# A change to a kernel

A Trainium2 kernel in raw Bass. Each change is traced through the code before it is run; then its result is given, and at the end why.

## The inputs

From the reference program:

~~~python
kernel_name = 'mk_xattn_ffn_d2_seqx_r4_218cd8'
~~~

The reference program's inputs, by name, type and shape:

~~~text
x: float32 [4, 1024, 256]
ctx_1024: float32 [4, 77, 256]
mask_SxS2_bk1: bool [1024, 77]
L0_xattn_W_q: float32 [256, 256]
L0_xattn_b_q: float32 [256]
L0_xattn_W_k: float32 [256, 256]
L0_xattn_b_k: float32 [256]
L0_xattn_W_v: float32 [256, 256]
L0_xattn_b_v: float32 [256]
L0_xattn_W_o: float32 [256, 256]
L0_xattn_b_o: float32 [256]
L0_ffn_Wg: float32 [256, 32]
L0_ffn_W1: float32 [32, 256, 128]
L0_ffn_W2: float32 [32, 128, 256]
L0_ffn_W3: float32 [32, 256, 128]
L0_ffn_Ws1: float32 [256, 256]
L0_ffn_Ws2: float32 [256, 256]
L0_ffn_Ws3: float32 [256, 256]
L1_xattn_Wq: float32 [256, 256]
L1_xattn_bq: float32 [256]
L1_xattn_Wk: float32 [256, 256]
L1_xattn_bk: float32 [256]
L1_xattn_Wv: float32 [256, 256]
L1_xattn_bv: float32 [256]
L1_xattn_We: float32 [256, 256]
L1_xattn_be: float32 [256]
L1_ffn_k0: bool [512, 1024]
L1_ffn_k1: bool [1024, 1024]
L1_ffn_k2: bool [1024, 256]
L1_ffn_s0: float32 []
L1_ffn_s1: float32 []
L1_ffn_s2: float32 []
~~~

## The kernel

This version passes the check below. Parts that the changes do not touch are left out, as marked.

~~~python
import math
from contextlib import ExitStack
import concourse.bass as bass
from concourse import mybir
F32, F32R = mybir.dt.float32, mybir.dt.float32r
BF16, F16 = mybir.dt.bfloat16, mybir.dt.float16
I32, U32, U8 = mybir.dt.int32, mybir.dt.uint32, mybir.dt.uint8
ALU = mybir.AluOpType
ACT = mybir.ActivationFunctionType
X_AXIS = mybir.AxisListType.X
ds = bass.ds
P = 128
BATCH, SEQ, D = 4, 1024, 256
KC = D // P
TOKENS = BATCH * SEQ
TILES = TOKENS // P
MT = 4
MACROS = TILES // MT
MW = MT * P
# ... lines 20 to 23 left out
GROUP = P // GROUPS
# ... lines 25 to 32 left out
EXPERTS, TOPK, HID = 32, 4, 128
CAP = 4 * TOKENS * TOPK // EXPERTS
ETILES = TOKENS * TOPK // P + EXPERTS
AHEAD = 8
REGION = CAP + P
SLOTS = EXPERTS * REGION
ROW = D + 3 * TOPK
# ... lines 40 to 42 left out
GATED_EARLY, SCATTERED_EARLY, TURNED_EARLY = 6, 4, 7
CUT = 10
# ... lines 45 to 47 left out
HALF = AHEAD // 2
LOADS = 8
PAIRS = TILES // 2
PW = 2 * P
FIRST = 3
# ... lines 53 to 58 left out
SECOND_LOAD = 84
# ... lines 60 to 62 left out
FEAT = 1024
FC = FEAT // P
# ... lines 65 to 67 left out
def every(eng, n, body, width=2):
# ... lines 69 to 79 left out
class Steps:
    def __init__(self, eng, sem, per=0):
        self.eng, self.sem, self.per, self.base, self.n = eng, sem, per, 0, 0
# ... lines 83 to 85 left out
    def done(self, ins):
        self.n += 1
        ins.then_inc(self.sem, 1)
        self.eng.wait_ge(self.sem, self.base + self.n)
def build(nc, a, out):
# ... lines 91 to 93 left out
    def sem(name):
        n_sem[0] += 1
        in_use.append(nc.alloc_semaphore(f"{name}_{n_sem[0]}"))
        return in_use[-1]
# ... lines 98 to 110 left out
    x_rows = nc.dram_tensor("x_rows", (SLOTS + P, ROW), F32, kind="Internal").ap()
    y_rows = nc.dram_tensor("y_rows", (TOKENS * TOPK, D), F32, kind="Internal").ap()
    X = always("X", [P, TILES, D])
    ident = always("ident", [P, P])
# ... lines 115 to 117 left out
    before = always("before", [P, P], BF16)
# ... lines 119 to 138 left out
    b0_flat, b1_flat, b2_flat = (b[:].rearrange("p c n -> p (c n)").bitcast(F32) for b in (B0, B1, B2))
    class Norm:
        def __init__(self, st, sem=sem):
# ... lines 142 to 145 left out
            self.summed, self.var_ready, self.var_eps, self.rstd_ready, self.held = (
                sem(n) for n in ("stats_summed", "var_ready", "var_eps", "rstd_ready", "held"))
# ... lines 148 to 168 left out
    def turn(pe, XN, psX):
        for c in range(KC):
            for t in range(MT):
                last = pe.transpose(psX[:, c, t * P:(t + 1) * P], XN[:, t, c * P:(c + 1) * P], ident[:])
# ... lines 173 to 177 left out
    def columns(sp, dst, row, loaded):
        turned = row.rearrange("(r o w) -> r w o", r=GROUPS, o=KC)
        with nc.allow_non_contiguous_dma(reason="one value of a bias to each partition"):
            for r in range(GROUPS):
                sp.dma_start(dst[r * GROUP:(r + 1) * GROUP, :], turned[r]).then_inc(loaded, 16)
# ... lines 183 to 193 left out
    class KeysValues:
        def __init__(self, st, carve, w, psK, psE):
# ... lines 196 to 209 left out
            self.k_in, self.v_in, self.bv_in, self.rows_in, self.k_ready, self.k_done, self.k_out, self.v_done, self.v_out = (
                sem(s) for s in ("k_in", "v_in", "bv_in", "bk_in", "k_ready", "k_done", "k_out", "v_done", "v_out"))
            self.v_stored, self.v_back, self.vs_blank, self.placed, self.v1_out, self.finished = (
                sem(s) for s in ("v_stored", "v_back", "vs_blank", "v_placed", "v1_out", "v_finished"))
            self.v_topped, self.v_turned, self.v_paired, self.v_spread, self.v_scaled, self.own_s = (
                sem(s) for s in ("v_topped", "v_turned", "v_paired", "v_spread", "v_scaled", "kv_own"))
# ... lines 216 to 267 left out
        def blanks(self, eng):
            eng.memset(self.VS[:, :, :, HD:VW], 1.0).then_inc(self.vs_blank, 1)
            eng.memset(KB[:, :, :, :, KEYS:KEYW], 0.0)
        def place_keys(self, eng):
            for o in range(KC):
                eng.wait_ge(self.k_out, o + 1)
                for b in range(BATCH):
                    eng.tensor_tensor(
                        KB[:, b, o, :, 0:KEYS], self.KT[:, o, b].unsqueeze(1).to_broadcast([P, 2, KEYS]),
                        side_of_row[:].unsqueeze(2).to_broadcast([P, 2, KEYS]), ALU.mult)
        def place_values(self, eng):
            eng.wait_ge(self.v_back, 16 * BATCH)
            for c in range(PCH):
                last = eng.tensor_tensor(
                    self.VC[:, :, 3 * c:3 * c + 3], self.VR[:, :, c].unsqueeze(2).to_broadcast([P, BATCH, 3, VW]),
                    head_of_pair[:, c, HEAD0[c]:HEAD0[c] + 3].unsqueeze(1).unsqueeze(3).to_broadcast(
                        [P, BATCH, 3, VW]), ALU.mult)
            last.then_inc(self.placed, 1)
# ... lines 286 to 292 left out
        def turn_top(self, pe):
            pe.wait_ge(self.v_topped, 1)
            pe.transpose(self.psE[0:1, 0:KEYS], self.v_top[:], ident[0:KEYS, 0:KEYS]).then_inc(self.v_turned, 1)
# ... lines 296 to 327 left out
    class Queries:
        def __init__(self, st, w):
# ... lines 330 to 336 left out
            self.psX = [banks(st, "psX", [P, KC, MW]) for _ in range(2)]
            self.psQ = banks(st, "psQ", [P, KC, MW])
            self.q_in, self.bias_in, self.wq_ready = (sem(s) for s in ("q_in", "bias_in", "wq_ready"))
            self.shift_ready, self.xn_ready, self.turned, self.x_out, self.q_done, self.q_out = (
                sem(s) for s in ("shift_ready", "xn_ready", "turned", "x_out", "q_done", "q_out"))
# ... lines 342 to 369 left out
        def high(self, act, m):
# ... lines 371 to 373 left out
            act.activation(self.XT[m % 2][:], self.psX[m % 2][:], ACT.Copy).then_inc(self.x_out, 1)
# ... lines 375 to 381 left out
        def turn_in(self, pe, m):
# ... lines 383 to 385 left out
            turn(pe, self.XN[m % 2], self.psX[m % 2]).then_inc(self.turned, 1)
# ... lines 387 to 397 left out
    def front(w):
# ... lines 399 to 406 left out
        kv = KeysValues(st, lambda n, s: space(st, n, s)[:], w, [psK[:, 0], psK[:, 1]], psK[:, 0])
        ctx_in, mask_in, cleared, consts, ident_ready, zeroed, ctx_turned, ctx_out, side_ready = (sem(s) for s in (
            "ctx_in", "mask_in", "cleared", "consts", "ident_ready", "zeroed", "ctx_turned", "ctx_out", "side_ready"))
        x_in = [sem("x_in") for _ in range(MACROS)]
        x_flat = a["x"].rearrange("b s d -> (b s) d")
        with nc.Block() as block:
            @block.sync
            def _(sp):
# ... lines 415 to 419 left out
                kv.load(sp)
                q.load(sp)
                for m in range(1, MACROS):
# ... lines 423 to 427 left out
                kv.store(sp)
                sp.dma_start(x_rows[SLOTS:SLOTS + P, :], zero_row[:, 0:ROW]).then_inc(cleared, 16)
                sp.wait_ge(cleared, 32)
                kv.fetch(sp)
            @block.gpsimd
            def _(pool):
                ready = Steps(pool, consts)
                ready.done(pool.memset(ones[:], 1.0))
                pool.affine_select(out=ident[:], in_=ones[:], compare_op=ALU.is_equal, fill=0.0, base=0,
# ... lines 437 to 458 left out
                q.power(pool, 0)
                kv.blanks(pool)
                q.power(pool, 1)
                q.power(pool, 2)
                pool.wait_ge(side_ready, 1)
# ... lines 464 to 471 stand in the diff
                dve.tensor_reduce(side_of_row[:], head_of_row[:].rearrange("p (r j) -> p j r", j=2), X_AXIS,
                                  ALU.add).then_inc(side_ready, 1)
                def stats(m):
                    dve.wait_ge(x_in[m], 16)
                    q.stats(dve, m)
                stats(0)
                stats(1)
                for m in range(MACROS):
                    if m + 2 < MACROS:
                        stats(m + 2)
                    if m == 0:
# ... lines 483 to 486 left out
                        dve.tensor_scalar(minus_ident[:], ident[:], -1.0, None, ALU.mult)
                    if m == 0:
                        kv.values_out(dve)
                        kv.top(dve)
                    if m == 2:
                        kv.power(dve)
                    if m == 3:
                        kv.scale(dve)
# ... lines 495 to 497 left out
                    if m == 6:
                        kv.low(dve)
            @block.scalar
            def _(act):
# ... lines 502 to 506 left out
                kv.permute(act)
                q.apply(act, 0)
                kv.keys_out(act)
                q.high(act, 0)
                q.weights_high(act)
                q.apply(act, 1)
                for m in range(MACROS):
                    if m + 1 < MACROS:
                        q.high(act, m + 1)
# ... lines 516 to 522 stand in the diff
                pe.wait_ge(ident_ready, 1)
                pe.wait_ge(ctx_in, 16)
                for c in range(KC):
                    for b in range(BATCH):
                        last = pe.transpose(q.psQ[:, c, b * P:b * P + KEYS], ctx[:, b, c * P:(c + 1) * P],
                                            ident[0:KEYS, 0:KEYS])
                    last.then_inc(ctx_turned, 1)
                pe.wait_ge(ctx_out, KC)
                kv.keys(pe)
                q.turn_in(pe, 0)
                kv.values(pe)
                for m in range(MACROS):
                    if m + 1 < MACROS:
                        q.turn_in(pe, m + 1)
                    if m == 2:
                        kv.turn_top(pe)
                    if m == 3:
                        kv.spread(pe)
# ... lines 541 to 547 left out
    def fetch_first(sp, fetched):
        for p in range(FIRST):
            sp.dma_start(first_rows(p), outputs_of(p)).then_inc(fetched[p], 16)
    class Feed:
        def __init__(self, st, w, fetched):
# ... lines 553 to 561 left out
            self.fetched = fetched + [sem("fetched") for _ in range(GBUFS)]
            self.q_in, self.bias_in, self.wq_ready = (sem(s) for s in ("q_in", "bias_in", "wq_ready"))
            self.halved, self.paired, self.summed, self.sum_own = (sem(s) for s in ("halved", "paired", "summed", "sum_own"))
            self.stats_out, self.var_ready, self.var_eps, self.rstd_ready, self.shift_ready = (
                sem(s) for s in ("stats_out", "var_ready", "var_eps", "rstd_ready", "shift_ready"))
            self.xn_ready, self.turned, self.x_out, self.q_done, self.q_out = (
                sem(s) for s in ("xn_ready", "turned", "x_out", "q_done", "q_out"))
        def due(self, t, k, first):
            p, rest = divmod(t - k, 2)
            return [p] if rest == 0 and first <= p < PAIRS else []
        def rows(self, p):
            return first_rows(p) if p < FIRST else self.G[(p - FIRST) % GBUFS][:]
        def landed(self, eng, p):
            if p < FIRST:
                eng.wait_ge(self.fetched[p], 16)
            else:
                eng.wait_ge(self.fetched[FIRST + (p - FIRST) % GBUFS], 16 * ((p - FIRST) // GBUFS + 1))
# ... lines 579 to 581 left out
        def fetch(self, sp):
            for p in range(FIRST, PAIRS):
                if p - GBUFS >= FIRST:
                    sp.wait_ge(self.summed, p - GBUFS + 1)
                sp.dma_start(self.rows(p), outputs_of(p)).then_inc(self.fetched[FIRST + (p - FIRST) % GBUFS], 16)
        def halve(self, pool, p):
            self.landed(pool, p)
            g, n = self.rows(p), p - FRONT + 1
# ... lines 590 to 605 left out
        def add(self, dve, p):
            x, g = X[:, 2 * p:2 * p + 2, :], self.rows(p)
            if self.by_vector(p):
                self.landed(dve, p)
# ... lines 610 to 654 left out
        def turn(self, pe, p, dst):
            pe.wait_ge(self.xn_ready, p + 1)
            for c in range(KC):
                for i in range(2):
                    last = pe.transpose(dst[:, c, i * P:(i + 1) * P], self.XN[p % 2][:, i, c * P:(c + 1) * P], ident[:])
# ... lines 660 to 669 left out
    def attend(w, masked, clear_outputs, load_ahead, tail=None, gate=None, fetched=None):
        st = ExitStack()
        feed = Feed(st, w, fetched) if fetched else None
# ... lines 673 to 685 left out
        loaded, padded, scored, max_ready, shifted, expd, turned, hi_out, lo_out = (sem(s) for s in (
            "loaded", "padded", "scored", "max_ready", "shifted", "expd", "turned", "hi_out", "lo_out"))
        pv_done, rden_ready, normed, c_turned, c_out, y_done, added, biased, y_cleared, wo_scaled = (sem(s) for s in (
# ... lines 689 to 737 left out
        with nc.Block() as block:
            @block.sync
            def _(sp):
# ... lines 741 to 746 left out
                sp.dma_start(wo[:], w["wo"].rearrange("(c p) n -> p c n", p=P)).then_inc(loaded, 16)
                sp.dma_start(bo[:], w["bo"].rearrange("(o n) -> o n", o=1).to_broadcast([P, D])).then_inc(loaded, 16)
# ... lines 749 to 760 left out
            def _(pool):
# ... lines 762 to 768 left out
                if feed:
                    for p in range(PAIRS + 1):
                        if p < PAIRS:
                            feed.power(pool, p)
                        if p == 1:
                            pool.wait_ge(loaded, 32)
# ... lines 775 to 780 left out
                else:
                    pool.wait_ge(loaded, 32)
# ... lines 783 to 805 left out
            def _(dve):
# ... lines 807 to 879 left out
                dve.wait_ge(loaded, 32)
# ... lines 881 to 946 left out
            def _(pe):
                def scores(t, u):
# ... lines 949 to 958 left out
                    for c in range(KC):
                        for r in range(GROUPS):
                            rows = slice(r * GROUP, (r + 1) * GROUP)
                            last = pe.matmul(psS[:, r, c * 2 * KEYW:(c + 1) * 2 * KEYW], QT[rows, c, t * P:(t + 1) * P],
                                             KB[rows, b, c].rearrange("p j k -> p (j k)"), start=c == 0 and not masked,
# ... lines 964 to 973 left out
                def turn_probs(t, u, g):
# ... lines 975 to 978 left out
                    for c in range(lo, hi):
                        last = pe.transpose(piece(t, g)[:, c - lo], flat[:, c * P:(c + 1) * P], ident[:])
# ... lines 981 to 994 left out
                def turn_context(t, u):
# ... lines 996 to 998 left out
                    for c in range(KC):
                        last = pe.transpose(psM[:, c * P:(c + 1) * P],
                                            CX[u][:].rearrange("p h v -> p (h v)")[:, c * P:(c + 1) * P], ident[:])
# ... lines 1002 to 1066 left out
        st.close()
    class Gate:
        def __init__(self, st):
            def keep(n):
                return nc.alloc_semaphore(f"gate_{n}")
# ... lines 1072 to 1077 stand in the diff
            self.wg = in_b2("wg", [P, KC, EXPERTS])
            self.dl, self.el = (in_b2(n, [P, MT, EXPERTS]) for n in ("dl", "el"))
            self.mx, self.sm, self.rs = (in_b2(n, [P, MT]) for n in ("mx", "sm", "rs"))
            self.top = in_b2("top", [P, MT, 8])
            self.idx = in_b2("idx", [P, MT, 8], U32)
# ... lines 1083 to 1108 left out
        def all_rows(self, sp):
            sp.wait_ge(self.tails_st, 16 * EXPERTS)
            for b in range(ROWBUFS):
                sp.wait_ge(self.scattered[b], SCATTERS * len(range(b, MACROS, ROWBUFS)))
        def recycled(self, eng, m):
            if m >= ROWBUFS:
                eng.wait_ge(self.scattered[m % ROWBUFS], SCATTERS * (m // ROWBUFS))
# ... lines 1116 to 1131 left out
        def scatter(self, pool, m, lo, hi, in_step):
# ... lines 1133 to 1135 left out
            for i in range(lo, hi):
                in_step(i)
                pool.indirect_dma_start(
                    x_rows[:, :], bass.IndirectOffsetOnAxis(ap=self.slot_s[m % ROWBUFS][:, i:i + 1], axis=0),
                    self.rows[m % ROWBUFS][:, i // TOPK, :], None, bounds_check=SLOTS - 1, oob_is_err=False,
                ).then_inc(self.scattered[m % ROWBUFS], 16)
        def apply(self, act, m, h):
            u = m % 2
            act.wait_ge(self.off_ready, m + 1)
            if h == 0:
                self.recycled(act, m)
                act.activation(self.rows[m % ROWBUFS][:, :, D + TOPK:D + 2 * TOPK], pair_id[:, m * MT:(m + 1) * MT, :], ACT.Copy)
            for i in (2 * h, 2 * h + 1):
                last = act.activation(self.rows[m % ROWBUFS][:, i:i + 1, 0:D], X[:, m * MT + i:m * MT + i + 1, :], ACT.Identity,
# ... lines 1150 to 1158 left out
        def tops(self, act, m):
            act.wait_ge(self.topped, m + 1)
            for t in range(MT):
                last = act.activation(self.rows[m % ROWBUFS][:, t, D + 2 * TOPK:], self.top[:, t, 0:TOPK], ACT.Identity,
                                      scale=self.rs[:, t:t + 1])
            last.then_inc(self.top_out, 1)
        def turn(self, pe, m, h, dst):
            pe.wait_ge(self.xn_ready, 2 * m + h + 1)
            for c in range(KC):
                for i in range(2):
                    last = pe.transpose(dst[:, c, i * P:(i + 1) * P],
                                        self.rows[m % ROWBUFS][:, 2 * h + i, c * P:(c + 1) * P], ident[:])
# ... lines 1171 to 1215 left out
        def index(self, dve, m):
# ... lines 1217 to 1221 left out
            self.own.done(dve.tensor_scalar(self.rows[m % ROWBUFS][:, :, D:D + TOPK], self.idx[:, :, 0:TOPK], 1.0, None, ALU.add))
        def mark(self, dve, m):
            self.own.done(dve.tensor_tensor(
                self.hot, self.rows[m % ROWBUFS][:, :, D:D + TOPK].unsqueeze(3).to_broadcast([P, MT, TOPK, EXPERTS]),
# ... lines 1226 to 1228 left out
        def place(self, dve, m):
# ... lines 1230 to 1236 left out
            self.own.done(dve.scalar_tensor_tensor(out=self.pos, in0=self.pen, scalar=float(4 * SLOTS), in1=self.pos,
# ... lines 1238 to 1244 left out
    class Tail:
        def __init__(self, norm, XN, name):
            self.norm, self.XN = norm, XN
            self.xn_ready, self.turned = sem(f"{name}_xn_ready"), sem(f"{name}_turned")
        def join(self, added, psS):
            self.added, self.psX = added, psS[:, 0:KC, :]
# ... lines 1251 to 1262 left out
        def turn_first(self, pe):
            pe.wait_ge(self.xn_ready, 1)
            turn(pe, self.XN, self.psX).then_inc(self.turned, 1)
    class LastTail(Tail):
        def __init__(self, norm, XN, XH, XL):
            super().__init__(norm, XN, "last")
            self.XH, self.XL = XH, XL
            self.x_hi, self.x_lo = sem("first_x_hi"), sem("first_x_lo")
        def vector(self, dve, t):
            self.statistics(dve, t)
            if t == 0:
                dve.wait_ge(self.x_hi, 1)
                dve.tensor_tensor(self.XL, self.psX, self.XH, ALU.subtract).then_inc(self.x_lo, 1)
        def scalar(self, act, t):
            if t == -1:
                act.wait_ge(self.turned, 1)
                act.activation(self.XH, self.psX, ACT.Copy).then_inc(self.x_hi, 1)
# ... lines 1280 to 1286 stand in the diff
        w1, w3 = gate.w1, b0_flat[:, 0:KC * SHID].rearrange("p (c n) -> p c n", c=KC)
        spread = gate.prod.rearrange("p t k e -> p (t k e)").rearrange("p (k u j) -> p k u j", k=2, u=2)
        tails_f, ntile = gate.tails_f, gate.ntile
        tails = space(st, "tails", [P, EXPERTS], I32)
        nt_i = [space(st, "nt_i", [P, EXPERTS], I32) for _ in range(2)]
# ... lines 1292 to 1294 left out
        psX = banks(st, "psX", [P, KC, MW])
# ... lines 1296 to 1298 left out
        psL = psX[:, 0, 0:MT * EXPERTS].rearrange("p (t e) -> p t e", e=EXPERTS)
        gate.psC = psR[:, 0:(MT + 1) * EXPERTS].rearrange("p (t e) -> p t e", e=EXPERTS)
# ... lines 1301 to 1303 left out
        homes = dict(wk=early, wv=early, WK=early, KT=early, VS=late, VR=late, VC=third, bk=late,
                     bv=carver(plan_all[:].rearrange("p k j -> p (k j)").bitcast(F32)))
        kv = KeysValues(st, lambda n, s: homes[n](n, s), next_w, [psX[:, 0], psX[:, 1]],
                        psR[:, 384:512])
        h_done, silu_s, hs_s, z_done, z_added, w2_in, plan_s, plan_spread, plan_read, w3_in = (
            sem(s) for s in ("h_done", "silu", "hs", "z_done", "z_added", "w2_in", "plan_ready", "plan_spread", "plan_read", "w3_in"))
        tails_s, tails_st = sem("tails_ready"), gate.tails_st
        own_s, plan_own = sem("own"), sem("plan_own")
        GATED = list(range(GATED_EARLY, MACROS))
# ... lines 1313 to 1315 left out
        with nc.Block() as block:
            @block.sync
            def _(sp):
                sp.dma_start(w3, a["ws3"].rearrange("(c p) n -> p c n", p=P)).then_inc(w3_in, 16)
                sp.dma_start(w2[:], a["ws2"].rearrange("(c p) n -> p c n", p=P)).then_inc(w2_in, 16)
                kv.load(sp)
                kv.store(sp)
                kv.fetch(sp)
                def down(m):
                    sp.wait_ge(h_done, (m + 1) * 2 * KC)
                    load_down(sp, 2 * m, 2)
                    load_down(sp, EXPERTS // 2 + 2 * m, 2)
# ... lines 1328 to 1330 left out
                regs = [sp.alloc_register(f"tail_{n}") for n in range(LOADS)]
                for e in range(0, EXPERTS, LOADS):
                    sp.reg_load(regs, tails[0:1, e:e + LOADS])
                    for n in range(LOADS):
                        row = sp.snap(regs[n], min_val=(e + n) * REGION, max_val=(e + n) * REGION + CAP)
# ... lines 1336 to 1341 stand in the diff
                def in_step(n):
                    b, j = divmod(n - 3, STEPS)
                    if n < 3:
                        return
                    if j in (0, 1, 4, 5):
                        pool.wait_ge(h_done, min(4 * b + (1, 2, 0, 0, 3, 4)[j], 4 * MACROS))
                    elif j in (2, 3) and b:
                        pool.wait_ge(z_done, 2 * b + j - 3)
                gate.power(pool, MACROS - 1)
                for m in range(SCATTERED_EARLY, MACROS):
                    first = CUT if m == SCATTERED_EARLY else 0
                    gate.scatter(pool, m, first, MT * TOPK, lambda i: in_step((m - SCATTERED_EARLY) * MT * TOPK + i - CUT))
            @block.vector
            def _(dve):
                gate.own = Steps(dve, own_s)
                def plan():
                    own = Steps(dve, plan_own)
                    own.done(dve.scalar_tensor_tensor(out=counts[:], in0=expert_id[:], scalar=-float(REGION), in1=gate.base[:],
                                                      op0=ALU.mult, op1=ALU.add))
                    own.done(dve.tensor_scalar(tails_f, counts[:], float(CAP), None, ALU.min))
                    dve.scalar_tensor_tensor(out=tails[:], in0=expert_id[:], scalar=float(REGION), in1=tails_f,
                                             op0=ALU.mult, op1=ALU.add).then_inc(tails_s, 1)
                    own.done(dve.tensor_scalar(nt_i[0][:], counts[:], float(CAP), float(P - 1), ALU.min, ALU.add))
# ... lines 1365 to 1382 left out
                    own.done(dve.tensor_scalar(aj[:], aj[:], float(SLOTS), None, ALU.min))
                    for k, v in enumerate((ej, aj)):
                        for u in range(2):
                            last = dve.tensor_scalar(spread[:, k, u, :], ident[:], v[:, u:u + 1], None, ALU.mult)
                    last.then_inc(plan_s, 1)
                def plan_out():
                    dve.wait_ge(plan_spread, 1)
                    dve.wait_ge(kv.v_out, 2)
                    dve.tensor_copy(plan_all[:], psR[:].rearrange("p (k j) -> p k j", k=2))
                    dve.tensor_scalar(own_f[:], psR[:, 0:ETILES], 1.0, None, ALU.add).then_inc(plan_read, 1)
# ... lines 1393 to 1398 left out
                def add_shared(m):
                    for h in range(2):
                        dve.wait_ge(z_done, m * 2 + h + 1)
                        x = X[:, ds(m * MT + 2 * h, 2), :]
                        dve.tensor_tensor(x, x, psZ[h][:], ALU.add).then_inc(z_added, 1)
                def body(b):
# ... lines 1405 to 1409 left out
                    if b == KEYS_AT + 2:
                        kv.values_out(dve)
                    if b == PLAN_AT + 1:
                        plan_out()
                    if b == TOP_AT:
                        kv.power(dve)
                    if b == TOP_AT + 1:
                        kv.scale(dve)
# ... lines 1418 to 1426 left out
                    if b == KEYS_AT + 1:
                        kv.place_keys(dve)
                    if b == KEYS_AT + 2:
                        kv.top(dve)
                    if b == TOP_AT + 2:
                        kv.place_values(dve)
                    if b == TOP_AT + 3:
                        kv.low(dve)
                for b in range(MACROS):
                    body(b)
                add_shared(MACROS - 1)
            @block.scalar
            def _(act):
# ... lines 1440 to 1444 left out
                def rest_out(m):
                    act.wait_ge(gate.turned, 2 * m + 2)
                    act.activation(QT[:, :, m * MW:(m + 1) * MW], psX[:], ACT.Copy).then_inc(gate.xt_out, 2)
                for m in range(TURNED_EARLY, MACROS):
                    for h in range(2):
                        gate.apply(act, m, h)
                for b in range(MACROS):
# ... lines 1452 to 1456 left out
                    if b == KEYS_AT:
                        kv.permute(act)
                    silu(b, 1)
                    if b + TURNED_EARLY < MACROS:
                        rest_out(b + TURNED_EARLY)
                    if b == KEYS_AT:
                        kv.keys_out(act)
                    if b == TOP_AT + 2:
                        kv.high(act)
            @block.tensor
            def _(pe):
                def up(m, o):
                    for j, (w, loaded) in enumerate(((w1, gate.w1_in), (w3, w3_in))):
                        if m == 0 and o == 0:
                            pe.wait_ge(loaded, 16)
# ... lines 1472 to 1480 left out
                def rest_in(m):
                    pe.wait_ge(gate.l_shift, GATED[m - TURNED_EARLY] + 1)
                    for h in range(2):
                        gate.turn(pe, m, h, psX[:, :, h * MW // 2:(h + 1) * MW // 2])
# ... lines 1485 to 1496 left out
                for b in range(MACROS):
# ... lines 1498 to 1504 left out
                    if b == TOP_AT:
                        pe.wait_ge(plan_read, 1)
                        kv.turn_top(pe)
                    if b == TOP_AT + 1:
                        kv.spread(pe)
                    up(b, 1)
                    if b == KEYS_AT + 1:
                        kv.values(pe)
                    if b + TURNED_EARLY < MACROS:
# ... lines 1514 to 1519 left out
                        pe.wait_ge(plan_s, 1)
                        pe.matmul(psR[:], ones[:], spread.rearrange("p k u j -> p (k u j)"), start=True,
                                  stop=True).then_inc(plan_spread, 1)
                    if b == KEYS_AT:
                        pe.wait_ge(gate.l_shift, MACROS)
# ... lines 1525 to 1531 stand in the diff
        both = [space(st, "both", [P, HALF, 2, TOPK]) for _ in range(2)]
        to_gate = [space(st, "to_gate", [P, HALF, 2]) for _ in range(2)]
        pair = [space(st, "pair", [P, HALF], I32) for _ in range(2)]
        XT = [space(st, "XT", [P, KC, P]) for _ in range(2)]
        SG = [space(st, "SG", [P, HID]) for _ in range(2)]
        HB = [space(st, "HB", [P, HID]) for _ in range(2)]
        HT = [space(st, "HT", [P, P]) for _ in range(2)]
        YB = [space(st, "YB", [P, D]) for _ in range(AHEAD)]
        psX = [banks(st, "psX", [P, KC, P]) for _ in range(2)]
        psH = [banks(st, "psH", [P, 2 * HID]) for _ in range(2)]
        psT = [banks(st, "psT", [P, P]) for _ in range(2)]
# ... lines 1543 to 1549 stand in the diff
        w2 = W2.rearrange("p e n -> p (e n)")
        binary.place(st)
        with nc.Block() as block:
            @block.sync
            def _(sp):
                regs = [sp.alloc_register(f"first_row_{n}") for n in range(AHEAD)]
                def fetch(j, u, g):
# ... lines 1557 to 1573 stand in the diff
            @block.gpsimd
            def _(pool):
                def body(j, u, g):
                    pool.wait_ge(y_out, j + 1)
                    pool.indirect_dma_start(
                        y_rows[:, :], bass.IndirectOffsetOnAxis(ap=pair[u // HALF][:, u % HALF:u % HALF + 1], axis=0),
                        YB[u][:], None, bounds_check=TOKENS * TOPK - 1, oob_is_err=False).then_inc(stored[u], 16)
                for j in range(ETILES):
                    body(j, j % AHEAD, j // AHEAD)
            @block.scalar
            def _(act):
                def turned_out(j, v):
# ... lines 1586 to 1588 left out
                    act.activation(XT[v][:], psX[v][:], ACT.Copy).then_inc(xt_out, 1)
                turned_out(0, 0)
                turned_out(1, 1)
                def body(j, u, g):
# ... lines 1593 to 1596 left out
                    if not from_end(j, ETILES, 2):
                        turned_out(j + 2, u % 2)
                    if j in CONVERT_AT:
                        binary.convert(act, CONVERT_AT.index(j))
                for j in range(ETILES):
                    body(j, j % AHEAD, j // AHEAD)
            @block.vector
# ... lines 1604 to 1610 stand in the diff
                    own.done(dve.tensor_tensor(mine[h][:], rows[:, :, D:D + TOPK],
                                               own_f[:, ds(j, HALF)].unsqueeze(2).to_broadcast([P, HALF, TOPK]),
                                               ALU.is_equal))
                    own.done(dve.tensor_tensor(both[h][:], rows[:, :, D + TOPK:].rearrange("p t (b k) -> p t b k", b=2),
                                               mine[h][:].unsqueeze(2).to_broadcast([P, HALF, 2, TOPK]), ALU.mult))
                    own.done(dve.tensor_reduce(to_gate[h][:], both[h][:], X_AXIS, ALU.add))
                    if not below(j, AHEAD):
                        for i in range(HALF):
                            dve.wait_ge(stored[h * HALF + i], g * 16)
                    own.done(dve.tensor_scalar(pair[h][:], to_gate[h][:, :, 0], NOWHERE, None, ALU.add))
                    dve.sem_inc(met, 1)
                def y_store(j, u, g):
                    dve.wait_ge(y_done, j + 1)
                    if g is not None:
                        dve.wait_ge(stored[u], g * 16)
                    dve.tensor_scalar(YB[u][:], psY[u % 2][:], to_gate[u // HALF][:, u % HALF, 1:2], None,
                                      ALU.mult).then_inc(y_out, 1)
                def body(j, u, g):
                    if u % HALF == 2:
                        meta(j - 2, u // HALF, g)
# ... lines 1631 to 1640 left out
                    if not below(j, 2):
                        y_store(j - 2, (u - 2) % AHEAD, None if below(j, AHEAD + 2) else (g if u >= 2 else g - 1))
                    if j == CONVERT_AT[0] - 2:
                        binary.lines(dve)
                    if j in SUBTRACT_AT:
                        binary.difference(dve, SUBTRACT_AT.index(j))
                for j in range(ETILES):
                    body(j, j % AHEAD, j // AHEAD)
                dve.wait_ge(h_turned, ETILES)
                dve.tensor_copy(HT[1][:], psT[1][:]).then_inc(ht_out, 1)
                for k in (2, 1):
                    y_store(ETILES - k, AHEAD - k, ETILES // AHEAD - 1)
            @block.tensor
            def _(pe):
                pe.wait_ge(w_loaded[0], w_loaded[1])
                def turn_x(j, u, g):
                    pe.wait_ge(gathered[u], g * 16 + 16)
# ... lines 1658 to 1664 stand in the diff
                    pe.reg_load(regs[j // EXPERT_LOADS % 2], plan_all[0:1, 0, j:j + EXPERT_LOADS])
                def expert(j):
                    return pe.snap(regs[j // EXPERT_LOADS % 2][j % EXPERT_LOADS], min_val=0, max_val=EXPERTS - 1)
                def up(j, v, e):
                    pe.wait_ge(xt_out, j + 1)
                    if not below(j, 2):
                        pe.wait_ge(h_out, j - 1)
                    for c in range(KC):
                        last = pe.matmul(psH[v][:], XT[v][:, c], w13[c][:, ds(e * (2 * HID), 2 * HID)],
                                         start=c == 0, stop=c == KC - 1)
                    last.then_inc(h_done, 1)
                def turn_h(j, v):
# ... lines 1677 to 1679 left out
                    pe.transpose(psT[v][:], HB[v][:], ident[:]).then_inc(h_turned, 1)
                def down(j, v, e):
# ... lines 1682 to 1684 left out
                    pe.matmul(psY[v][:], HT[v][:], w2[:, ds(e * D, D)], start=True, stop=True).then_inc(y_done, 1)
# ... lines 1686 to 1688 left out
                def body(j, u, g):
                    up(j, u % 2, expert(j))
                    if j % EXPERT_LOADS == LOAD_AT and j + EXPERT_LOADS < ETILES:
# ... lines 1692 to 1696 left out
                    if not from_end(j, ETILES, 2):
                        turn_x(j + 2, (u + 2) % AHEAD, g + 1 if u >= AHEAD - 2 else g)
                for j in range(ETILES):
                    body(j, j % AHEAD, j // AHEAD)
                turn_h(ETILES - 1, 1)
                down(ETILES - 2, 0, expert(ETILES - 2))
                down(ETILES - 1, 1, expert(ETILES - 1))
        st.close()
    class BinaryWeights:
        PIECE = FEAT // 2
        def place(self, st):
            self.k1 = space(st, "k1", [P, FC, FEAT], U8)
            flat = self.k1[:].rearrange("p c n -> p (c n)")
            self.k0 = flat[:, 0:2 * KC * FEAT].rearrange("p (c n) -> p c n", c=2 * KC)
            self.k2 = flat[:, 2 * KC * FEAT:2 * KC * FEAT + FC * D].rearrange("p (c n) -> p c n", c=FC)
            self.s3 = space(st, "s3", [P, 3])
            self.small = [space(st, n, [P, 3]) for n in ("negative", "positive", "sign", "twice", "size")]
            self.shrunk = space(st, "shrunk", [P, 2])
# ... lines 1715 to 1733 stand in the diff
            own.done(dve.tensor_scalar(neg[:], self.s3[:], 0.0, -1.0, ALU.is_lt, ALU.mult))
            own.done(dve.tensor_tensor(sign[:], pos[:], neg[:], ALU.add))
            own.done(dve.tensor_scalar(twice[:], sign[:], 2.0, None, ALU.mult))
            own.done(dve.tensor_tensor(size[:], self.s3[:], twice[:], ALU.mult))
            own.done(dve.tensor_tensor(scale[:], size[:, 0:1], size[:, 1:2], ALU.mult))
            own.done(dve.tensor_scalar(scale[:], scale[:], self.s3[:, 2:3], 1.0 / SHRINK, ALU.mult, ALU.mult))
            dve.tensor_scalar(self.shrunk[:, 0:1], twice[:, 1:2], SHRINK, None, ALU.mult)
            dve.tensor_scalar(self.shrunk[:, 1:2], sign[:, 1:2], -SHRINK, None, ALU.mult).then_inc(self.lines_s, 1)
# ... lines 1742 to 1748 stand in the diff
            if i == 0:
                act.wait_ge(self.lines_s, 1)
            if c < FC:
                act.activation(B1[:, c, n], self.k1[:, c, n], ACT.Identity, scale=self.shrunk[:, 0:1],
                               bias=self.shrunk[:, 1:2]).then_inc(self.w1_out, 1)
            elif c < FC + KC:
                c -= FC
                act.wait_ge(self.diff_s, i - 2 * FC + 1)
                act.activation(B0[:, c, n], B0[:, c, n], ACT.Copy, scale=self.small[3][:, 0:1])
            else:
                c = 2 * (i - 2 * (FC + KC))
                act.activation(B2[:, c:c + 2, :], self.k2[:, c:c + 2, :], ACT.Identity, scale=self.line[:, 0:1],
                               bias=self.line[:, 1:2])
    def ffn(norm, XN, XH, XL, W0, W1, W2, scale):
        st = ExitStack()
        H = [[space(st, "H", [P, FC, MW], F16) for _ in range(2)] for _ in range(2)]
        OUT = [space(st, "OUT", [P, MT, D]) for _ in range(2)]
        psX = banks(st, "psX", [P, KC, MW])
        psA = [banks(st, "psA", [P, MW]) for _ in range(4)]
        psB = banks(st, "psB", [P, MT, D])
        xn_ready, turned, x_hi, x_lo, done, hi, lo, summed, final = (sem(n) for n in (
            "xn_ready", "turned", "x_hi", "x_lo", "product_done", "high_out", "low_out", "out_summed", "final"))
        stored = [sem("stored") for _ in range(2)]
        G = 2 * FC
        TURN_AT, SPLIT_AT = 2, 4
        with nc.Block() as block:
            @block.gpsimd
            def _(pool):
                every(pool, MACROS, lambda m, u, g: None if below(m, 2) else norm.power(pool, m, u))
            @block.vector
            def _(dve):
                def split_low(m):
                    dve.wait_ge(x_hi, m + 1)
                    dve.tensor_tensor(XL[:], psX[:], XH[:], ALU.subtract).then_inc(x_lo, 1)
                def relu_low(m, layer, o):
                    k = layer * FC + o
# ... lines 1785 to 1787 left out
                def finish(m, u, g):
                    dve.wait_ge(summed, m + 1)
                    if g is not None:
                        dve.wait_ge(stored[u], g * 16)
                    dve.scalar_tensor_tensor(out=OUT[u][:], in0=psB[:], scalar=scale[:, 0:1],
                                             in1=X[:, ds(m * MT, MT), :], op0=ALU.mult, op1=ALU.add).then_inc(final, 1)
                dve.sem_inc(xn_ready, 1)
                dve.sem_inc(x_lo, 1)
                def body(m, u, g):
                    last = isinstance(m, int) and m == MACROS - 1
                    for o in range(FC):
# ... lines 1799 to 1804 left out
                    for o in range(FC):
# ... lines 1806 to 1808 left out
                        if o == SPLIT_AT and not from_end(m, MACROS, 2):
                            norm.stats(dve, m + 2, u)
                every(dve, MACROS, body)
                finish(MACROS - 1, 1, MACROS // 2 - 1)
            @block.scalar
            def _(act):
                def split_high(m):
                    act.wait_ge(turned, m + 1)
                    act.activation(XH[:], psX[:], ACT.Copy).then_inc(x_hi, 1)
                def relu_high(m, layer, o):
                    k = layer * FC + o
# ... lines 1820 to 1824 left out
                def body(m, u, g):
                    for o in range(FC):
                        relu_high(m, 0, o)
                    for o in range(FC):
                        relu_high(m, 1, o)
                        if o == SPLIT_AT and not (isinstance(m, int) and m == MACROS - 1):
                            split_high(m + 1)
                every(act, MACROS, body)
            @block.tensor
            def _(pe):
# ... lines 1835 to 1854 left out
                def turn_in(m):
# ... lines 1856 to 1858 left out
                    turn(pe, XN, psX).then_inc(turned, 1)
                def rows_out(m):
                    if not below(m, 1):
                        pe.wait_ge(final, m)
                    for t in range(MT):
                        n = 0
                        for c in range(FC):
                            if t == 0:
                                pe.wait_ge(lo, m * G + FC + c + 1)
                            for part in range(2):
                                last = pe.matmul(psB[:, t, :], H[1][part][:, c, t * P:(t + 1) * P], W2[:, c, :],
                                                 start=n == 0, stop=n == 2 * FC - 1)
# ... lines 1871 to 1873 left out
                def body(m, u, g):
                    for o in range(FC):
                        column(m, o, o, W0, (XH, XL), KC, lambda c: pe.wait_ge(x_lo, m + 1))
                    for o in range(FC):
                        column(m, FC + o, o, W1, H[0], FC, lambda c: pe.wait_ge(lo, m * G + c + 1) if c > FC - 4 else None)
                        if o == TURN_AT and not (isinstance(m, int) and m == MACROS - 1):
                            turn_in(m + 1)
                    rows_out(m)
                every(pe, MACROS, body)
            @block.sync
            def _(sp):
                def body(m, u, g):
                    sp.wait_ge(final, m + 1)
                    sp.sem_inc(norm.held, 1)
                    sp.dma_start(out_rows[ds(m * MW, MW), :].rearrange("(t p) d -> p t d", p=P),
                                 OUT[u][:]).then_inc(stored[u], 16)
                every(sp, MACROS, body)
                for u in range(2):
                    sp.wait_ge(stored[u], 16 * MACROS // 2)
        st.close()
    out_rows = out.rearrange("b s d -> (b s) d")
    with whole:
        names = ("wq", "bq", "wk", "bk", "wv", "bv", "wo", "bo")
        layer0, layer1 = ({k: a[f"l{n}_{k}"] for k in names} for n in range(2))
        front(layer0)
        moe = ExitStack()
        W13 = [space(moe, "W13", [P, EXPERTS, 2 * HID]) for _ in range(KC)]
        W2 = qt_flat.rearrange("p (e n) -> p e n", e=EXPERTS)
        counts = space(moe, "counts", [P, EXPERTS])
        plan_all = space(moe, "plan_all", [P, 2, 2 * P], I32)
        own_f = space(moe, "own_f", [P, ETILES])
        w_loaded = nc.alloc_semaphore("experts_weights_loaded")
        fetched = [nc.alloc_semaphore(f"first_outputs_{p}") for p in range(FIRST)]
        def load_up(sp):
            for c in range(KC):
                for j, n in enumerate(("w1", "w3")):
                    sp.dma_start(W13[c][:, :, j * HID:(j + 1) * HID],
                                 a[n][:, c * P:(c + 1) * P, :].rearrange("e p h -> p e h")).then_inc(w_loaded, 16)
        def load_down(sp, e, n):
            sp.dma_start(W2[:, e:e + n], a["w2"][e:e + n].rearrange("e h d -> h e d")).then_inc(w_loaded, 16)
        gating = ExitStack()
# ... lines 1915 to 1923 stand in the diff
        norm = Norm(last, lambda n: nc.alloc_semaphore(f"last_{n}"))
        XN = space(last, "XN", [P, MT, D])
        XH, XL = (space(last, n, [P, KC, MW], F16) for n in ("XH", "XL"))
        attend(layer1, False, False, None, LastTail(norm, XN[:], XH[:], XL[:]), fetched=fetched)
        retire()
        ffn(norm, XN, XH, XL, B0, B1, B2, scale)
        last.close()
_INS = {
# ... lines 1932 to 1938 left out
    "k0": "L1_ffn_k0", "k1": "L1_ffn_k1", "k2": "L1_ffn_k2",
# ... lines 1940 to 1958 left out
~~~

## The check

Each version is built for the chip and then run in the instruction-level simulator with its race detector on. The run must end, and the outputs must be finite and agree with the reference within bounds. A version can fail by a data race, a semaphore race, a deadlock, NaN or inf, wrong values, a read of memory that it has not written, or a refusal by the build. The simulator fills memory that was never written with NaN and refuses most reads of bytes that still belong to an earlier tile.

## Change 1, to the kernel above

~~~diff
--- before.py
+++ after.py
@@ -464,8 +464,7 @@
                 kv.place_keys(pool)
                 for m in range(3, MACROS):
                     q.power(pool, m)
-                    if m == 5:
-                        kv.place_values(pool)
+                kv.place_values(pool)
             @block.vector
             def _(dve):
                 dve.wait_ge(consts, 3)
@@ -516,7 +515,7 @@
                     if m + 2 < MACROS:
                         q.apply(act, m + 2)
                     q.out(act, m)
-                    if m == 5:
+                    if m == 6:
                         kv.high(act)
             @block.tensor
             def _(pe):
@@ -1072,6 +1071,7 @@
             in_b1, in_b2 = carver(b1_flat), carver(b2_flat)
             self.rows = [in_b1("rows", [P, MT, ROW]) for _ in range(ROWBUFS - 1)]
             self.rows.append(space(st, "rows", [P, MT, ROW])[:])
+            self.first = b1_flat[:, 0:AHEAD * ROW].rearrange("p (j d) -> p j d", j=AHEAD)
             self.prod = in_b1("prod", [P, MT, TOPK, EXPERTS])
             self.pos, self.pen = (in_b1(n, [P, MT, EXPERTS]) for n in ("pos", "pen"))
             self.tails_f, self.ntile = (in_b1(n, [P, EXPERTS]) for n in ("tails_f", "ntile"))
@@ -1280,7 +1280,7 @@
         def tensor(self, pe, t):
             if t == -1:
                 self.turn_first(pe)
-    def route(gate, counts, plan_all, own_f, next_w, load_down):
+    def route(gate, counts, plan_all, own_f, next_w, load_down, gathered):
         st = ExitStack()
         SG, HS = (space(st, n, [P, KC, MW]) for n in ("SG", "HS"))
         w2 = space(st, "w2", [P, KC, D])
@@ -1336,6 +1336,13 @@
                         sp.dma_start(x_rows[ds(row, P), :], zero_row[:, 0:ROW]).then_inc(tails_st, 16)
                 for m in range(PLAN_AT, MACROS):
                     down(m)
+                sp.wait_ge(plan_read, 1)
+                regs = [sp.alloc_register(f"first_tile_{u}") for u in range(AHEAD)]
+                sp.reg_load(regs, plan_all[0:1, 1, 0:AHEAD])
+                gate.all_rows(sp)
+                for u in range(AHEAD):
+                    row = sp.snap(regs[u], min_val=0, max_val=SLOTS)
+                    sp.dma_start(gate.first[:, u, :], x_rows[ds(row, P), :]).then_inc(gathered[u], 16)
             @block.gpsimd
             def _(pool):
                 kv.blanks(pool)
@@ -1525,7 +1532,7 @@
                         kv.keys(pe)
                 shared_out(MACROS - 1)
         st.close()
-    def experts(W13, W2, w_loaded, plan_all, own_f, binary, gate, fetched):
+    def experts(W13, W2, w_loaded, plan_all, own_f, binary, gate, fetched, gathered):
         st = ExitStack()
         XG = space(st, "XG", [P, AHEAD, ROW])
         mine = [space(st, "mine", [P, HALF, TOPK]) for _ in range(2)]
@@ -1543,7 +1550,7 @@
         psY = [banks(st, "psY", [P, D]) for _ in range(2)]
         turned, xt_out, h_done, silu_s, h_out, h_turned, ht_out, y_done, y_out = (sem(s) for s in (
             "turned", "xt_out", "h_done", "silu", "h_out", "h_turned", "ht_out", "y_done", "y_out"))
-        gathered, stored = ([sem(s) for _ in range(AHEAD)] for s in ("gathered", "stored"))
+        stored = [sem("stored") for _ in range(AHEAD)]
         met, meta_own = (sem(s) for s in ("met", "meta_own"))
         META_STEPS = 4
         w13 = [w[:].rearrange("p e n -> p (e n)") for w in W13]
@@ -1557,17 +1564,18 @@
                     if u == 0:
                         sp.reg_load(regs, plan_all[0:1, 1, j:j + AHEAD])
                     row = sp.snap(regs[u], min_val=0, max_val=SLOTS)
-                    if g:
+                    if g > 1:
                         sp.wait_ge(turned, j - AHEAD + 1)
                         sp.wait_ge(met, 2 * g + u // HALF - 1)
                     sp.dma_start(XG[:, u, :], x_rows[ds(row, P), :]).then_inc(gathered[u], 16)
-                gate.all_rows(sp)
-                for j in range(ETILES):
+                for j in range(AHEAD, ETILES):
                     fetch(j, j % AHEAD, j // AHEAD)
                     if j == AHEAD:
-                        binary.load_first(sp)
-                    if j == SECOND_LOAD:
-                        binary.load_second(sp)
+                        binary.load_scales(sp)
+                    if j - AHEAD - 1 in range(FC):
+                        binary.load_first(sp, j - AHEAD - 1)
+                    if j - SECOND_LOAD in range(3 * KC):
+                        binary.load_second(sp, j - SECOND_LOAD)
                 for u in range(AHEAD):
                     sp.wait_ge(stored[u], 16 * ETILES // AHEAD)
                 fetch_first(sp, fetched)
@@ -1604,7 +1612,7 @@
             def _(dve):
                 own = Steps(dve, meta_own, META_STEPS)
                 def meta(j, h, g):
-                    rows = XG[:, h * HALF:(h + 1) * HALF, :]
+                    rows = (XG if g else gate.first)[:, h * HALF:(h + 1) * HALF, :]
                     own.tile(2 * g + h)
                     for i in range(HALF):
                         dve.wait_ge(gathered[h * HALF + i], g * 16 + 16)
@@ -1658,7 +1666,7 @@
                     if not below(j, 2):
                         pe.wait_ge(xt_out, j - 1)
                     for c in range(KC):
-                        last = pe.transpose(psX[u % 2][:, c], XG[:, u, c * P:(c + 1) * P], ident[:])
+                        last = pe.transpose(psX[u % 2][:, c], (XG if g else gate.first)[:, u, c * P:(c + 1) * P], ident[:])
                     last.then_inc(turned, 1)
                 regs = [[pe.alloc_register(f"expert_{k}_{n}") for n in range(EXPERT_LOADS)] for k in range(2)]
                 def load_experts(j):
@@ -1715,19 +1723,25 @@
             self.line = space(st, "line", [P, 2])
             self.loaded, self.loaded_second, self.own_s, self.lines_s, self.diff_s, self.w1_out = (sem(s) for s in (
                 "binary_loaded", "binary_loaded_second", "binary_own", "lines_ready", "k0_difference", "w1_out"))
-        def load_first(self, sp):
+        def load_scales(self, sp):
             for n in range(3):
                 sp.dma_start(self.s3[:, n:n + 1], a[f"s{n}"].rearrange("(o n) -> o n", o=1).to_broadcast(
                     [P, 1])).then_inc(self.loaded, 16)
-            sp.dma_start(self.k1[:], a["k1"].rearrange("(c p) n -> p c n", p=P)).then_inc(self.loaded, 16)
-        def load_second(self, sp):
-            sp.wait_ge(self.w1_out, 2 * FC)
-            for k, n in ((self.k0, "k0"), (self.k2, "k2")):
-                sp.dma_start(k, a[n].rearrange("(c p) n -> p c n", p=P)).then_inc(self.loaded_second, 16)
+        def load_first(self, sp, c):
+            sp.dma_start(self.k1[:, c, :], a["k1"][c * P:(c + 1) * P, :]).then_inc(self.loaded, 16)
+        def load_second(self, sp, i):
+            if i == 0:
+                sp.wait_ge(self.w1_out, 2 * FC)
+            if i < 2 * KC:
+                sp.dma_start(self.k0[:, i, :], a["k0"][i * P:(i + 1) * P, :]).then_inc(self.loaded_second, 16)
+            else:
+                c, n = (i - 2 * KC) * FC // KC, FC // KC
+                sp.dma_start(self.k2[:, c:c + n, :], a["k2"][c * P:(c + n) * P, :].rearrange(
+                    "(c p) n -> p c n", p=P)).then_inc(self.loaded_second, 16)
         def lines(self, dve):
             neg, pos, sign, twice, size = self.small
             own = Steps(dve, self.own_s)
-            dve.wait_ge(self.loaded, 64)
+            dve.wait_ge(self.loaded, 16 * (3 + FC))
             dve.memset(self.line[:, 0:1], 2.0)
             dve.memset(self.line[:, 1:2], -1.0)
             dve.tensor_scalar(pos[:], self.s3[:], 0.0, None, ALU.is_gt)
@@ -1742,7 +1756,7 @@
         def difference(self, dve, i):
             c, n = i // 2, slice(i % 2 * self.PIECE, (i % 2 + 1) * self.PIECE)
             if i == 0:
-                dve.wait_ge(self.loaded_second, 32)
+                dve.wait_ge(self.loaded_second, 16 * 3 * KC)
             dve.tensor_tensor(B0[:, c, n], self.k0[:, c, n], self.k0[:, KC + c, n], ALU.subtract).then_inc(self.diff_s, 1)
         def convert(self, act, i):
             c, n = i // 2, slice(i % 2 * self.PIECE, (i % 2 + 1) * self.PIECE)
@@ -1915,9 +1929,10 @@
         gate = Gate(gating)
         attend(layer0, True, True, load_up, gate=gate)
         retire()
-        route(gate, counts, plan_all, own_f, layer1, load_down)
+        gathered = [sem("gathered") for _ in range(AHEAD)]
+        route(gate, counts, plan_all, own_f, layer1, load_down, gathered)
         gating.close()
-        experts(W13, W2, (w_loaded, 16 * (2 * KC + 2 * MACROS)), plan_all, own_f, BinaryWeights(), gate, fetched)
+        experts(W13, W2, (w_loaded, 16 * (2 * KC + 2 * MACROS)), plan_all, own_f, BinaryWeights(), gate, fetched, gathered)
         moe.close()
         retire()
         last = ExitStack()
~~~

### Trace

1. The hunks in order.
 - front, pool: `kv.place_values(pool)` moves from after `q.power(pool, 5)` to after `q.power(pool, 7)`. It reads VR and writes VC, and `placed` comes later.
 - front, scalar: `kv.high(act)` moves from m == 5 to m == 6.
 - Gate: new view `self.first` over `b1_flat[:, 0:AHEAD * ROW]`.
 - route: takes `gathered`. The sync engine waits `plan_read`, loads 8 registers, calls `gate.all_rows`, and issues 8 DMAs into `gate.first`.
 - experts: takes `gathered`. `stored` is allocated alone. `fetch` starts at j = 8, its wait is now under `if g > 1`, and `all_rows` is gone there.
 - Binary loads are split into 3 scales, 8 pieces of k1 and 6 pieces of k0/k2.
 - `meta` and `turn_x` read `gate.first` when g is 0.
 - Wait totals become `16 * (3 + FC)` and `16 * 3 * KC`.
 - Top level: `gathered` is allocated after `retire()` and passed to both functions.

2. Front. Does the later `place_values` close a cycle with `high` and `low`? The pool first finishes powers 3 to 7. The last one depends on `stats(7)`, which the vector engine issues at its m = 5. Scalar `high` now comes after `q.out(act, 6)`, and vector `low` comes in its m == 6 trip, after the vector work of trips 0 to 5. Nothing printed makes power 7 depend on `kv.low`. The bodies of `high` and `low` are left out. No cycle shows in the printed lines.

3. Bytes of `gate.first`. ROW = 256 + 12 = 268, and 8 * 268 = 2144 words. One rows buffer is 4 * 268 = 1072 words, so `first` spans two such buffers exactly, if the carver packs from 0. FC * FEAT two-byte elements give 8 * 1024 / 2 = 4096 words, so the view fits. Four rows buffers in B1 would not fit beside prod and the rest, but two or three would (3216 + 512 + 256 + 64 = 4048). With at least two there, `first` does not reach `prod`. ROWBUFS is left out.

4. Are the old rows still being read when the new DMAs write? `all_rows` waits `tails_st` at 16 * 32 and every `scattered[b]` at its total, so the scatters have read their rows and x_rows has landed. The PE turn reads and the vector `mark` reads precede the routing counts. Those counts precede `plan_s`, then `plan_spread`, then `plan_read`, and the sync engine waits on `plan_read`. Ordered.

5. Is `plan_all` written before the register load? `plan_out` runs `dve.tensor_copy(plan_all[:], ...)`, then a `tensor_scalar` with `.then_inc(plan_read, 1)` on the same engine. The Trainium skill's TensorE page lists VectorE as strict FIFO, and the increment belongs to the later instruction. The reader is another engine waiting on that increment. Closed. The register names `first_tile_*` differ from `tail_*` and `first_row_*`.

6. Does route's sync stream hang at `all_rows`? Pool scatters wait on `h_done` and `z_done` through `in_step`. All calls of `down(m)` are issued before the new waits, so no PE or vector work needs a later sync instruction. Closed.

7. Semaphore lifetime. `gathered` is created after `retire()`. No other `retire()` is printed between route and experts, so the eight semaphores stay live. The count over the two functions is unchanged at 8 gathered plus 8 stored.

8. Increments and waits of `gathered[u]`, by hand for u = 0.
 - Route issues DMA A: `sp.dma_start(gate.first[:, 0, :], ...).then_inc(gathered[0], 16)`. Nothing in route waits on it, and the sync stream ends after u = 7.
 - Experts begins at `for j in range(AHEAD, ETILES)`. j = 8 gives u = 0, g = 1.
 - `if g > 1` is false, so there is no wait on `turned` or `met`. DMA B goes out: `sp.dma_start(XG[:, 0, :], ...).then_inc(gathered[0], 16)`.
 - The PE at tile 0 runs `pe.wait_ge(gathered[0], 0 * 16 + 16)` and then reads `gate.first[:, 0]`. `meta` for tile 0 waits the same value.

9. Does anything order DMA A's completion before DMA B's increments? Under the old `if g:`, fetch(8) waited `turned` >= 1, which the PE signals only after its own wait on `gathered[0]` >= 16. That wait kept the two DMAs of one slot apart. XG has no earlier reader at g = 1, so the data hazard on XG is absent, but the semaphore hazard is not. The replaced guard starts at j = 16, where `turned` >= 9 is awaited.

10. Could the shared sync queue order them? The Trainium skill's DMA page says completion is not FIFO per issuing engine, and that two DMAs in flight on one semaphore let a wait pass on a mix of their engine increments. Here 16 increments may come partly or wholly from B while A's rows are still landing. The block boundary holds engines, but no printed line there waits on a DMA. `fetch_first` similarly leaves DMAs to be awaited by `fetched` in a later function. The suspicion stands for all eight slots: the wait at 16 can be met by different increments.

11. Later trips. At j = 16, u = 0, g = 2, the waits are `turned` >= 9 and `met` >= 2 * 2 + 0 - 1 = 3. Tile 8's PE read is done, and so is meta for its half, so XG slot 0 is free and DMA B was observed at 32. At j = 159, u = 7, g = 19, the waits are `turned` >= 152 and `met` >= 38, covering tile 151. These trips are ordered.

12. Does `binary.convert` overwrite `gate.first` too early? k1 piece c goes out after fetch(9 + c), the last after fetch(16), which waited `turned` >= 9 and `met` >= 3. Both cover all 8 first tiles. `lines` waits 16 * 11 = 176, the full total of 3 + 8 DMAs, and conversion follows `lines_s`. Ordered.

13. Can that chain hang? `met` = 3 comes from meta(8), in vector body 10, so `lines` must run no earlier than that body. CONVERT_AT is left out. The second load totals 6 DMAs, 96, matching 16 * 3 * KC; indices 0 to 3 fill k0 and c = 0, 4 with n = 4 fill k2. Its first piece waits `w1_out` at 16, after all k1 reads. SUBTRACT_AT is left out too. Nothing printed shows a hang here.

14. Weighing. The overlay and the split loads close. The unguarded second increment of `gathered[u]` holds on every schedule as a missing order, since the program contains no wait between A and B, and it is met at the first expert tile. Stale or overlapping reads of `gate.first` would be its consequence, but the semaphore itself is the first thing at fault. The forecast is a semaphore race on `gathered`, with CONVERT_AT the lesser unknown.

Verdict before the run: it fails with a semaphore race (chance of passing: 10 in 100).

### Result

The version failed with a semaphore race.

~~~text
SemaphoreRace: PE (I-11696) waits for semaphore $100 gathered_180 >= 16, which can be met by SP (I-5606) (incremented it to 16) and also by SP (I-6545) (incremented it to 32): on hardware the wait may pass after either.
~~~

## Trying a fix

Step 9 found this fault. In the message, PE waits for `gathered_180` >= 16; the first SP increment, to 16, is route's DMA, and the second, to 32, is the `g == 1` DMA. SP must observe the first before issuing the second, in all eight slots.

~~~diff
--- before.py
+++ after.py
@@ -1565,4 +1565,6 @@
                         sp.reg_load(regs, plan_all[0:1, 1, j:j + AHEAD])
                     row = sp.snap(regs[u], min_val=0, max_val=SLOTS)
+                    if g == 1:
+                        sp.wait_ge(gathered[u], 16)
                     if g > 1:
                         sp.wait_ge(turned, j - AHEAD + 1)
~~~

Only route's DMA can meet the new wait at 16, so the second DMA's increments follow those that PE and `meta` count. No cycle arises: route has already issued all eight first DMAs. XG stays free for early fetches, and later trips keep their guards. The remaining risk is a hidden data race, likely only if a left-out carver places values over `gate.first`; that weighs little. Chance of passing: 88 in 100.

The patched version passed the check.

The patched version passed the check; it was not run on a chip. The patch cures the fault: the second load of a slot now follows the sixteen counted increments of the first. It gives up the overlap of those two loads, since SP waits for route's load of each slot. A separate semaphore for the `gate.first` loads would keep it, so the try's "SP must observe the first before issuing the second" is too strict: it holds only while the two loads share a semaphore. The forecast's carver risk is a guess at left-out lines; no data race was reported.

## Why change 1 failed

The deciding rule is the message's, and the Trainium skill's DMA page supports it: two DMAs in flight on one semaphore can fill a count before the first has landed. Before the change, `if g:` made the second fetch wait for `turned`, which follows the PE's own wait on the first. By that page a chip could read stale rows of `gate.first`; not run.

The trace in hindsight. The forecast was right. Steps 8 and 9 decided it: no wait at g = 1, and the old `if g:` as the lost guard. Step 10 overstates with the "wholly" of "partly or wholly from B". Both loads span 128 partitions, so likely k = 16 for each, and an increment lands after every earlier write of its SDMA engine, A's included. A mix remains: eight engines posting both give 16 while eight have posted nothing. The counts of steps 11 to 13 (9, 3, 152, 38, 176, 96) recount correctly. Steps 2, 3, 4 and 13 lean on left-out lines. The patched version, which keeps the overlay, split loads and moved `place_values`, settles those doubts for the simulator.

To carry over. When a change moves the first DMA of a slot to an earlier block and relaxes the guard of the next one, check that the second DMA is still ordered after each wait for the first count, or after the increments which that wait counts, or give the two separate semaphores; a fresh destination buffer removes the data hazard but not the count hazard.
